# A change to a kernel

A Trainium2 kernel in Tile for eight cores. Each change is traced through the code before it is run; then its result is given, and at the end why.

## The inputs

From the reference program:

~~~python
kernel_name = 'mk_decoder_postln_d1_seqx_r4_af7456'
~~~

The reference program's inputs, by name, type and shape, before any split over the cores:

~~~text
x: bfloat16 [4, 512, 512]
ctx_1024: bfloat16 [4, 512, 256]
L0_attn_Wqkv_w: bfloat16 [4096, 512]
L0_attn_Wqkv_b: bfloat16 [4096]
L0_attn_lambda_q1: bfloat16 [128]
L0_attn_lambda_k1: bfloat16 [128]
L0_attn_lambda_q2: bfloat16 [128]
L0_attn_lambda_k2: bfloat16 [128]
L0_attn_subln_w: bfloat16 [256]
L0_attn_out_w: bfloat16 [512, 2048]
L0_attn_out_b: bfloat16 [512]
L0_xattn_in_proj_w: bfloat16 [512, 256]
L0_xattn_conv_w: bfloat16 [512, 1, 4]
L0_xattn_conv_b: bfloat16 [512]
L0_xattn_x_proj_w: bfloat16 [48, 512]
L0_xattn_dt_proj_w: bfloat16 [512, 16]
L0_xattn_dt_proj_b: bfloat16 [512]
L0_xattn_A_log: bfloat16 [512, 16]
L0_xattn_D: bfloat16 [512]
L0_ffn_sw1: bfloat16 [256, 512]
L0_ffn_swg: bfloat16 [256, 512]
L0_ffn_sw2: bfloat16 [512, 256]
L0_ffn_rw1: bfloat16 [16, 256, 128]
L0_ffn_rwg: bfloat16 [16, 256, 128]
L0_ffn_rw2: bfloat16 [16, 128, 256]
L0_ffn_Wg: bfloat16 [16, 512]
L0_ffn_Wdown: bfloat16 [128, 512]
L0_ffn_Wup: bfloat16 [512, 128]
L0_ffn_biases: bfloat16 [16]
~~~

## The kernel

This version passes the check below. Lines that stand in the diff are not repeated here, as marked.

~~~python
import math
import concourse.bass as bass
import concourse.tile as tile
# ... lines 4 to 11 stand in the diff
ET = mybir.EngineType
P = 128
LI = 0.8 - 0.6 * math.exp(-0.3)
EPS = 1e-5
SCALE = 128 ** -0.5
def input_shard_spec():
    b = ("core_a", "core_b")
    return {
        "x": (b, None, None),
        "ctx_1024": (b, None, None),
        "L0_attn_out_w": (None, "hbm"),
        "L0_xattn_dt_proj_w": ("hbm", None),
        "L0_xattn_dt_proj_b": ("hbm",),
        "L0_xattn_A_log": ("hbm", None),
        "L0_xattn_D": ("hbm",),
    }
def kernel(tc, ins, outs):
    nc = tc.nc
    out = outs[0]
    x, ctx = ins["x"], ins["ctx_1024"]
    Wqkv, bqkv = ins["L0_attn_Wqkv_w"], ins["L0_attn_Wqkv_b"]
    pid = nc.partition_id()
    hf = pid % 2
    oh = 1 - hf
    from contextlib import ExitStack
    st = ExitStack()
# ... lines 38 to 46 stand in the diff
        ipT = T([P, 2, 512], BF, "ipT")
        xpT = T([P, 4, 48], BF, "xpT")
        owT = T([P, 8, 512], BF, "owT")
        tr = nc.sync.dma_start_transpose
        ipw = ins["L0_xattn_in_proj_w"]
        xpw = ins["L0_xattn_x_proj_w"]
        tr(out=ctxT[:], in_=ctx[0])
        tr(out=ipT[:, :, 0:256], in_=ipw[bass.ds(hf * 256, 256), :])
        tr(out=ipT[:, :, 256:512], in_=ipw[bass.ds(oh * 256, 256), :])
        tr(out=xpT[:, 0:2, :], in_=xpw[:, bass.ds(hf * 256, 256)])
        tr(out=xpT[:, 2:4, :], in_=xpw[:, bass.ds(oh * 256, 256)])
        tr(out=xT[:], in_=x[0])
# ... lines 59 to 65 stand in the diff
        wgT = T([P, 4, 16], BF, "wgT")
        sw2T = T([P, 2, 512], BF, "sw2T")
        wuT = T([P, 1, 512], BF, "wuT")
# ... lines 69 to 83 stand in the diff
        ld(out=rows[0:8, :], in_=r2(bqkv[bass.ds(hf * 1024, 1024)]))
        ld(out=rows[8:12, :], in_=r2(bqkv[bass.ds(hf * 512 + 2048, 512)]))
        cb = ins["L0_xattn_conv_b"]
        ld(out=rows[12:14, :], in_=r2(cb[bass.ds(hf * 256, 256)]))
        ld(out=rows[14:16, :], in_=r2(cb[bass.ds(oh * 256, 256)]))
        ld(out=rows[16:18, :], in_=r2(ins["L0_xattn_dt_proj_b"][:]))
        ld(out=rows[18:20, :], in_=r2(ins["L0_xattn_D"][:]))
        ld(out=rows[20:22, :], in_=r2(ins["L0_attn_subln_w"][:]))
        cwt = T([P, 4, 4], BF, "cwt")
        cw = ins["L0_xattn_conv_w"].rearrange("d o k -> d (o k)")
        ld(out=cwt[:, 0:2, :], in_=cw[bass.ds(hf * 256, 256), :].rearrange("(t p) k -> p t k", p=P))
        ld(out=cwt[:, 2:4, :], in_=cw[bass.ds(oh * 256, 256), :].rearrange("(t p) k -> p t k", p=P))
        alog = T([P, 2, 16], BF, "alog")
        ld(out=alog[:], in_=ins["L0_xattn_A_log"].rearrange("(t p) n -> p t n", p=P))
        dtw = T([P, 2, 16], BF, "dtw")
        ld(out=dtw[:], in_=ins["L0_xattn_dt_proj_w"].rearrange("(t p) n -> p t n", p=P))
        bv = T([1, 512], BF, "bv")
        ld(out=bv[:], in_=bqkv[bass.ds(hf * 512 + 3072, 512)].unsqueeze(0))
# ... lines 102 to 138 stand in the diff
        pc = PM([P, 22], BF)
        nc.tensor.transpose(pc[:], rows[:], ident[0:22, 0:22])
        nc.vector.tensor_copy(cols[:], pc[:])
        dtwT = T([16, 2, P], BF, "dtwT")
        for t in range(2):
            pc = PM([16, P], BF)
            nc.tensor.transpose(pc[:], dtw[:, t, :], ident[:])
            nc.vector.tensor_copy(dtwT[:, t, :], pc[:])
        diagD = T([P, 2, P], BF, "diagD")
        for t in range(2):
# ... lines 149 to 162 stand in the diff
            nc.scalar.activation(u[:, t, :], pt[:], AF.Silu, bias=cols[:, 12 + t:13 + t])
        pt = PM([48, 512])
        for t in range(4):
            nc.tensor.matmul(pt[:], xpT[:, t, :], u[:, t, :], start=(t == 0), stop=(t == 3))
# ... lines 167 to 180 stand in the diff
            pt = PM()
            nc.tensor.matmul(pt[:], dtwT[:, t, :], xdbl[0:16, :], start=True, stop=True)
            nc.scalar.activation(dt_[:, t, :], pt[:], AF.Softplus, bias=cols[:, 16 + t:17 + t])
            nc.vector.tensor_tensor(du[:, t, :], dt_[:, t, :], u[:, t, :], op=ALU.mult)
        An = T([P, 2, 16], F32, "An")
        nc.scalar.activation(An[:], alog[:], AF.Exp)
        nc.vector.tensor_scalar(An[:], An[:], -1.0, None, op0=ALU.mult)
        lp = T([P, 2, P], F32, "lp")
        for k in range(2):
            nc.vector.tensor_tensor(lp[:, k, :], lamv[:, 2 * k, :], lamv[:, 2 * k + 1, :], op=ALU.mult)
        ls = T([P, 2], F32, "ls")
        nc.vector.reduce_sum(ls[:], lp[:], axis=AX.X)
        le = T([P, 2], F32, "le")
        nc.scalar.activation(le[:], ls[:], AF.Exp)
        lam = T([P, 2], F32, "lam")
# ... lines 196 to 209 stand in the diff
        for i in range(4):
            pt = PM()
            for c in range(4):
                nc.tensor.matmul(pt[:], xT[:, c, i * P:(i + 1) * P], wq[:, c, 1536:2048], start=(c == 0), stop=False)
# ... lines 214 to 223 stand in the diff
                n = 4 * g + k
# ... lines 225 to 265 stand in the diff
            W = (i + 1) * P
            mx = wk.tile([P, 8], BF, name="mx")
            for m in range(8):
                kk = 8 + (m // 4) * 2 + m % 2
                sp = ps.tile([P, 512], F32, name="sp")
                nc.tensor.matmul(sp[:, 0:W], qk[:, m, i * P:(i + 1) * P], qk[:, kk, 0:W], start=True, stop=False)
                nc.tensor.matmul(sp[:, i * P:W], ident[:], cmask[:], start=False, stop=True)
                nc.vector.reduce_max(mx[:, m:m + 1], sp[:, 0:W], axis=AX.X)
            pc = PM([8, P], BF)
            nc.tensor.transpose(pc[:], mx[:], ident[:])
            mT = wk.tile([8, P], BF, name="mT")
            nc.vector.tensor_copy(mT[:], pc[:])
            return mT
        def attn_fin(i, ost, ssq):
# ... lines 280 to 289 stand in the diff
                    nc.tensor.matmul(pt[:, hh, :], ost[:, hh, eb * P:(eb + 1) * P], dg[:, hh, :], start=True, stop=True)
                nc.vector.tensor_scalar(oT[:, eb], pt[:], subl[:, eb:eb + 1], None, op0=ALU.mult)
# ... lines 292 to 302 stand in the diff
                me = logical_to_physical_core_id(arm.logical)
                pe = logical_to_physical_core_id(arm.logical - r + (r ^ 1))
                pa = PhysicalAddress.from_phys(pe)
                cc.remote_dma(dst(r % 2), src(r % 2), remote_sem=sem, pid=pa.pnc, routing_id=pa.rid, dma_engine_mask=get_dma_mask_from_physical(me, pe))
        def send_tile(i):
            pair_send(lambda h: recvP[:, i, :], lambda h: psb[:, i, :], cc.sems[i])
            cc.wait_inc(cc.sems[i], 16, acquire=[recvP[:, i, :]])
        def send_y():
# ... lines 311 to 330 stand in the diff
            mv = wp.tile([P, 2], F32, name=nm + "mv")
            nc.vector.bn_aggr(mv[:], bs[:])
            rs = wp.tile([P, 1], F32, name=nm + "rs")
# ... lines 334 to 365 stand in the diff
        mvo = p2.tile([P, 2, 2], F32, name="mvo")
        rso = p2.tile([P, 2], F32, name="rso")
        nc.vector.tensor_copy(mvo[:], mvs[:, bass.ds(hf * 2, 2), :])
# ... lines 369 to 395 stand in the diff
                nc.tensor.matmul(pt[:, 0:16], x2T[:, c, s * P:(s + 1) * P], wgT[:, c, :], start=(c == 0), stop=(c == 3))
            pr = w2.tile([P, 16], F32, name="pr")
            nc.scalar.activation(pr[:], pt[:, 0:16], AF.Exp, scale=-1.0)
            nc.vector.tensor_scalar(pr[:], pr[:], 1.0, None, op0=ALU.add)
            nc.vector.reciprocal(pr[:], pr[:])
            sl = w2.tile([P, 16], F32, name="sl")
            nc.vector.tensor_tensor(sl[:], pr[:], gbias[:], op=ALU.add)
            m8 = w2.tile([P, 8], F32, name="m8")
            nc.vector.max(m8[:], sl[:])
            rp = w2.tile([P, 16], F32, name="rp")
            nc.vector.match_replace(out=rp[:], in_to_replace=m8[:], in_values=sl[:], imm_value=-1e30)
            nc.vector.tensor_tensor(rp[:], rp[:], sl[:], op=ALU.not_equal)
            nc.vector.tensor_tensor(pr[:], pr[:], rp[:], op=ALU.mult)
# ... lines 409 to 423 stand in the diff
            u_ = w2.tile([P, 2, 256], BF, name="u_", bufs=3)
            e = nc.gpsimd if k % 2 else nc.vector
            e.tensor_tensor(u_[:].rearrange("p a b -> p (a b)"), t_[:], r_[:], op=ALU.mult)
            return u_
        gp = pA.tile([P, 512], F32, name="gp", tag="g")
        hp = pA.tile([P, 512], F32, name="hp", tag="h")
        for blk in range(2):
            for c in range(4):
                nc.tensor.matmul(gp[:, blk * 256:(blk + 1) * 256], swgT[:, c, blk * P:(blk + 1) * P], x2T[:, c, :], start=(c == 0), stop=(c == 3))
            for c in range(4):
                nc.tensor.matmul(hp[:, blk * 256:(blk + 1) * 256], sw1T[:, c, blk * P:(blk + 1) * P], x2T[:, c, :], start=(c == 0), stop=(c == 3))
        u_ = glu(gp[:], hp[:], 0)
        for s in range(2):
            for blk in range(2):
                nc.tensor.matmul(pout[:, s, :], u_[:, blk, s * P:(s + 1) * P], sw2T[:, blk, :], start=(blk == 0), stop=False)
        for e in range(16):
            if e % 2 == 0:
# ... lines 441 to 447 stand in the diff
            for blk in range(2):
                sl_ = slice(e * 256 + blk * P, e * 256 + (blk + 1) * P)
                nc.tensor.matmul(gp[:, blk * 256:(blk + 1) * 256], rwgT[:, 0, sl_], xlT[:], start=True, stop=True)
                nc.tensor.matmul(hp[:, blk * 256:(blk + 1) * 256], rw1T[:, 0, sl_], xw[:, e % 2, :], start=True, stop=True)
            u_ = glu(gp[:], hp[:], e)
            for blk in range(2):
                nc.tensor.matmul(accT[:], rw2T[:, blk, e * P:(e + 1) * P], u_[:, blk, :], start=(e == 0 and blk == 0), stop=(e == 15 and blk == 1))
        aT = p2.tile([P, 256], BF, name="aT")
        nc.scalar.activation(aT[:], accT[:], AF.Copy)
        fin = p2.tile([P, 2, 512], F32, name="fin")
        res = p2.tile([P, 2, 512], BF, name="res")
        for s in range(2):
            nc.tensor.matmul(pout[:, s, :], aT[:, s * P:(s + 1) * P], wuT[:, 0, :], start=False, stop=True)
# ... lines 461 to 470 stand in the diff
~~~

## The check

Each version is built for the chip and then run in the instruction-level simulator with its race detector on. The run must end, and the outputs must be finite and agree with the reference within bounds. A version can fail by a data race, a semaphore race, a deadlock, NaN or inf, wrong values, a read of memory that it has not written, or a refusal by the build. The simulator fills memory that was never written with NaN and refuses most reads of bytes that still belong to an earlier tile. Tile gives a tile its slot at its first write; tiles of one tag take their slots in the order in which the code first writes them, while other ready work may be reordered; a deadlock over slots is found when the kernel is built.

## Change 1, to the kernel above

~~~diff
--- before.py
+++ after.py
@@ -4,8 +4,7 @@
 from concourse import mybir
 from concourse.libnrt import get_dma_mask_from_physical, logical_to_physical_core_id, PhysicalAddress
 from concourse.masks import make_identity, make_causal_mask
-from concourse.kernels.custom_comms.mesh import tile_mesh_allgather_device
-F32, BF = mybir.dt.float32, mybir.dt.bfloat16
+F32, BF, FH = mybir.dt.float32, mybir.dt.bfloat16, mybir.dt.float16
 AF = mybir.ActivationFunctionType
 ALU = mybir.AluOpType
 AX = mybir.AxisListType
@@ -38,9 +37,12 @@
     st2 = ExitStack()
     with st:
         cp = st.enter_context(tc.sbuf_pool(name="cp", bufs=1))
+        ph1 = ExitStack()
         dp = st.enter_context(tc.tile_pool(name="dp", bufs=1, space=bass.MemoryType.DRAM))
+        c1 = ph1.enter_context(tc.sbuf_pool(name="c1", bufs=1))
+        C1 = {"xT", "ctxT", "ipT", "xpT", "Bb", "Cb", "qk", "vt", "dt_", "du", "u", "lp", "lamv", "bv", "rows"}
         def T(shape, dt, name):
-            return cp.tile(shape, dt, name=name)
+            return (c1 if name in C1 else cp).tile(shape, dt, name=name, tag=name)
         xT = T([P, 4, 512], BF, "xT")
         wq = T([P, 4, 2048], BF, "wq")
         ctxT = T([P, 2, 512], BF, "ctxT")
@@ -59,7 +61,6 @@
         tr(out=wq[:, :, 0:1024], in_=Wqkv[bass.ds(hf * 1024, 1024), :])
         tr(out=wq[:, :, 1024:1536], in_=Wqkv[bass.ds(hf * 512 + 2048, 512), :])
         tr(out=wq[:, :, 1536:2048], in_=Wqkv[bass.ds(hf * 512 + 3072, 512), :])
-        tr(out=owT[:], in_=ins["L0_attn_out_w"][:, :])
         swgT = T([P, 4, 256], BF, "swgT")
         sw1T = T([P, 4, 256], BF, "sw1T")
         wdT = T([P, 4, 128], BF, "wdT")
@@ -69,15 +70,17 @@
         rwgT = T([P, 1, 4096], BF, "rwgT")
         rw1T = T([P, 1, 4096], BF, "rw1T")
         rw2T = T([P, 2, 2048], BF, "rw2T")
-        tr(out=swgT[:], in_=ins["L0_ffn_swg"][:, :])
-        tr(out=sw1T[:], in_=ins["L0_ffn_sw1"][:, :])
-        tr(out=wdT[:], in_=ins["L0_ffn_Wdown"][:, :])
-        tr(out=wgT[:], in_=ins["L0_ffn_Wg"][:, :])
-        tr(out=rwgT[:], in_=ins["L0_ffn_rwg"].rearrange("e h l -> (e h) l"))
-        tr(out=rw1T[:], in_=ins["L0_ffn_rw1"].rearrange("e h l -> (e h) l"))
-        tr(out=rw2T[:], in_=ins["L0_ffn_rw2"].rearrange("e l h -> (e l) h"))
-        tr(out=sw2T[:], in_=ins["L0_ffn_sw2"][:, :])
-        tr(out=wuT[:], in_=ins["L0_ffn_Wup"][:, :])
+        def late_loads():
+            tr(out=owT[:], in_=ins["L0_attn_out_w"][:, :])
+            tr(out=swgT[:], in_=ins["L0_ffn_swg"][:, :])
+            tr(out=sw1T[:], in_=ins["L0_ffn_sw1"][:, :])
+            tr(out=wdT[:], in_=ins["L0_ffn_Wdown"][:, :])
+            tr(out=wgT[:], in_=ins["L0_ffn_Wg"][:, :])
+            tr(out=rwgT[:], in_=ins["L0_ffn_rwg"].rearrange("e h l -> (e h) l"))
+            tr(out=rw1T[:], in_=ins["L0_ffn_rw1"].rearrange("e h l -> (e h) l"))
+            tr(out=rw2T[:], in_=ins["L0_ffn_rw2"].rearrange("e l h -> (e l) h"))
+            tr(out=sw2T[:], in_=ins["L0_ffn_sw2"][:, :])
+            tr(out=wuT[:], in_=ins["L0_ffn_Wup"][:, :])
         ld = nc.scalar.dma_start
         rows = T([22, P], BF, "rows")
         r2 = lambda ap: ap.rearrange("(a b) -> a b", b=P)
@@ -102,37 +105,37 @@
         lamv = T([P, 4, P], BF, "lamv")
         for k, nm in enumerate(("lambda_q1", "lambda_k1", "lambda_q2", "lambda_k2")):
             ld(out=lamv[:, k, :], in_=ins["L0_attn_" + nm][:].partition_broadcast(P))
-        outb = T([P, 512], BF, "outb")
-        ld(out=outb[:], in_=ins["L0_attn_out_b"][:].partition_broadcast(P))
+        outb = T([1, 512], BF, "outb")
+        ld(out=outb[:], in_=ins["L0_attn_out_b"][:].unsqueeze(0))
         gbias = T([P, 16], BF, "gbias")
         ld(out=gbias[:], in_=ins["L0_ffn_biases"][:].partition_broadcast(P))
-        xr = T([P, 4, 512], BF, "xr")
+        xr = c1.tile([P, 4, 512], BF, name="xr")
         ld(out=xr[:], in_=x[0].rearrange("(s p) d -> p s d", p=P))
+        nc.vector.tensor_scalar(outb[:], outb[:], 0.5, None, op0=ALU.mult)
         ident = T([P, P], BF, "ident")
         make_identity(nc, ident[:])
+        identh = T([P, P], FH, "identh")
+        nc.vector.tensor_copy(identh[:], ident[:])
         cmask = T([P, P], BF, "cmask")
         make_causal_mask(nc, cmask[:], mask_val=-1e30)
         epsc = T([P, 1], F32, "epsc")
         nc.vector.memset(epsc[:], EPS)
         onesr = T([1, P], BF, "onesr")
         nc.vector.memset(onesr[:], 1.0)
-        zr = T([1, 512], BF, "zr")
-        nc.vector.memset(zr[:], 0.0)
         sel16 = T([16, 16, P], BF, "sel16")
         nc.vector.tensor_copy(sel16[:], ident[0:16, 0:16].unsqueeze(2).to_broadcast([16, 16, P]))
         nsel = T([8, 8, P], BF, "nsel")
         nc.vector.tensor_scalar(nsel[:], sel16[0:8, 0:8, :], -1.0, None, op0=ALU.mult)
-        dgc = T([P, 4, 4, P], BF, "dgc")
+        pm = ph1.enter_context(tc.psum_pool(name="pm", bufs=2))
+        ps = ph1.enter_context(tc.psum_pool(name="ps", bufs=2))
+        po_ = ph1.enter_context(tc.psum_pool(name="po", bufs=3))
+        py = ph1.enter_context(tc.psum_pool(name="py", bufs=1))
+        wk = ph1.enter_context(tc.sbuf_pool(name="wk", bufs=2))
+        mb = ph1.enter_context(tc.sbuf_pool(name="mb", bufs=2))
+        dgc = mb.tile([P, 4, 4, P], BF, name="dgc", tag="dA")
         for t in range(4):
             for k in range(4):
                 nc.gpsimd.tensor_scalar(dgc[:, t, k, :], ident[:], cwt[:, t, k:k + 1], None, op0=ALU.mult)
-        ph1 = ExitStack()
-        pm = ph1.enter_context(tc.psum_pool(name="pm", bufs=2))
-        ps = ph1.enter_context(tc.psum_pool(name="ps", bufs=2))
-        po_ = ph1.enter_context(tc.psum_pool(name="po", bufs=1))
-        py = ph1.enter_context(tc.psum_pool(name="py", bufs=1))
-        wk = ph1.enter_context(tc.sbuf_pool(name="wk", bufs=2))
-        mb = ph1.enter_context(tc.sbuf_pool(name="mb", bufs=2))
         def PM(shape=(P, 512), dt=F32):
             return pm.tile(list(shape), dt, name="pmt", tag="pmt")
         cols = T([P, 22], F32, "cols")
@@ -149,14 +152,14 @@
             nc.vector.tensor_scalar(diagD[:, t, :], ident[:], cols[:, 18 + t:19 + t], None, op0=ALU.mult)
         subl = T([P, 2], F32, "subl")
         nc.vector.tensor_scalar(subl[:], cols[:, 20:22], 1.0 - LI, None, op0=ALU.mult)
-        xin = T([P, 4, 515], BF, "xin")
+        xin = mb.tile([P, 4, 515], FH, name="xin", tag="dA")
         nc.vector.memset(xin[:, :, 0:3], 0.0)
-        u = T([P, 4, 512], BF, "u")
+        u = T([P, 4, 512], FH, "u")
         for t in range(4):
             pt = PM()
             for c in range(2):
                 nc.tensor.matmul(pt[:], ipT[:, c, t * P:(t + 1) * P], ctxT[:, c, :], start=(c == 0), stop=(c == 1))
-            nc.vector.tensor_copy(xin[:, t, 3:515], pt[:])
+            nc.scalar.activation(xin[:, t, 3:515], pt[:], AF.Copy)
             pt = PM()
             for k in range(4):
                 nc.tensor.matmul(pt[:], dgc[:, t, k, :], xin[:, t, k:k + 512], start=(k == 0), stop=(k == 3))
@@ -167,14 +170,13 @@
         xdbl = T([48, 512], BF, "xdbl")
         nc.vector.tensor_copy(xdbl[:], pt[:])
         bcd = dp.tile([32, 512], BF, name="bcd")
-        nc.scalar.dma_start(out=bcd[:], in_=xdbl[16:48, :])
-        BC = []
-        for g in range(4):
-            bt = mb.tile([P, 4, 512], BF, name="Bt", bufs=3)
-            ct = mb.tile([P, 4, 512], BF, name="Ct", bufs=2)
-            nc.gpsimd.dma_start(out=bt[:], in_=bcd[4 * g:4 * g + 4, :].partition_broadcast(P))
-            nc.gpsimd.dma_start(out=ct[:], in_=bcd[16 + 4 * g:20 + 4 * g, :].partition_broadcast(P))
-            BC.append((bt, ct))
+        nc.sync.dma_start(out=bcd[:], in_=xdbl[16:48, :])
+        Bb = T([P, 16, 512], BF, "Bb")
+        Cb = T([P, 16, 512], BF, "Cb")
+        for lo, hi in ((0, 2), (2, 4), (4, 8), (8, 12), (12, 16)):
+            nc.sync.dma_start(out=Bb[:, lo:hi, :], in_=bcd[lo:hi, :].partition_broadcast(P))
+            nc.sync.dma_start(out=Cb[:, lo:hi, :], in_=bcd[16 + lo:16 + hi, :].partition_broadcast(P))
+        late_loads()
         dt_ = T([P, 2, 512], F32, "dt_")
         du = T([P, 2, 512], BF, "du")
         for t in range(2):
@@ -196,14 +198,14 @@
         nc.vector.memset(lam[:, 0:1], 1.0)
         nc.vector.tensor_tensor(lam[:, 1:2], le[:, 1:2], le[:, 0:1], op=ALU.subtract)
         nc.vector.tensor_scalar(lam[:, 1:2], lam[:, 1:2], -LI, None, op0=ALU.add)
-        qk = T([P, 12, 512], BF, "qk")
-        vt = T([P, 4, 2, 260], BF, "vt")
+        qk = T([P, 12, 512], FH, "qk")
+        vt = T([P, 4, 2, 260], FH, "vt")
         nc.gpsimd.memset(vt[:, :, :, 256:257], 1.0)
         for m in range(12):
             pt = PM()
             for c in range(4):
                 nc.tensor.matmul(pt[:], wq[:, c, m * P:(m + 1) * P], xT[:, c, :], start=(c == 0), stop=(c == 3))
-            if m % 2:
+            if m % 3 != 2:
                 nc.scalar.activation(qk[:, m, :], pt[:], AF.Identity, bias=cols[:, m:m + 1])
             else:
                 nc.vector.tensor_scalar(qk[:, m, :], pt[:], cols[:, m:m + 1], None, op0=ALU.add)
@@ -214,10 +216,10 @@
             nc.tensor.matmul(pt[:], onesr[:], bv[:], start=False, stop=True)
             nc.scalar.activation(vt[:, i, :, 0:256], pt[:].rearrange("p (g e) -> p g e", g=2), AF.Identity)
         yps = {}
-        ysb = T([P, 2, 2, 256], BF, "ysb")
+        ysb = T([P, 2, 2, 256], FH, "ysb")
         def mamba_chunk(t, g):
             if g == 0:
-                yps[t] = py.tile([P, 512], F32, name="yps%d" % t)
+                yps[t] = py.tile([P, 512], F32, name="yps")
                 nc.tensor.matmul(yps[t][:], diagD[:, t, :], u[:, t, :], start=True, stop=False)
             dA = mb.tile([P, 4, 512], F32, name="dA")
             for k in range(4):
@@ -225,41 +227,42 @@
                 nc.scalar.activation(dA[:, k, :], dt_[:, t, :], AF.Exp, scale=An[:, t, n:n + 1])
             nc.gpsimd.memset(dA[:, :, 0:1], 0.0)
             dB = mb.tile([P, 4, 512], BF, name="dB")
-            nc.gpsimd.tensor_tensor(dB[:], BC[g][0][:], du[:, t, :].unsqueeze(1).to_broadcast([P, 4, 512]), op=ALU.mult)
-            h = mb.tile([P, 4, 512], BF, name="h")
+            nc.gpsimd.tensor_tensor(dB[:], Bb[:, 4 * g:4 * g + 4, :], du[:, t, :].unsqueeze(1).to_broadcast([P, 4, 512]), op=ALU.mult)
+            h = mb.tile([P, 4, 512], BF, name="h", bufs=3)
             nc.vector.tensor_tensor_scan(h[:].rearrange("p a b -> p (a b)"), dA[:].rearrange("p a b -> p (a b)"), dB[:].rearrange("p a b -> p (a b)"), 0.0, op0=ALU.mult, op1=ALU.add)
-            hC = mb.tile([P, 4, 512], BF, name="hC")
+            hC = h
             e = nc.gpsimd if g % 2 else nc.vector
-            e.tensor_tensor(hC[:], h[:], BC[g][1][:], op=ALU.mult)
+            e.tensor_tensor(hC[:], h[:], Cb[:, 4 * g:4 * g + 4, :], op=ALU.mult)
             for k in range(4):
                 nc.tensor.matmul(yps[t][:], ident[:], hC[:, k, :], start=False, stop=(g == 3 and k == 3))
             if g == 3:
                 nc.vector.tensor_copy(ysb[:, :, t, :], yps[t][:].rearrange("p (h l) -> p h l", h=2))
-        psb = T([P, 4, 512], BF, "psb")
+        psb = T([P, 4, 512], FH, "psb")
         def attn_head(i, hh, ost, ssq, mT):
             g = hh // 2
             W = (i + 1) * P
-            po = po_.tile([P, 2, 512], F32, name="po")
+            pj = []
             for j in range(2):
                 m = hh * 2 + j
                 kk = 8 + g * 2 + j
                 sp = ps.tile([P, 512], F32, name="sp")
+                nc.tensor.matmul(sp[:, 0:W].rearrange("p (a b) -> p a b", b=P), nsel[:, m, :], mT[:].unsqueeze(1).to_broadcast([8, i + 1, P]), start=True, stop=False)
                 for jj in range(i + 1):
-                    o_ = sp[:, jj * P:(jj + 1) * P]
-                    nc.tensor.matmul(o_, qk[:, kk, jj * P:(jj + 1) * P], qk[:, m, i * P:(i + 1) * P], start=True, stop=False)
-                    if jj == i:
-                        nc.tensor.matmul(o_, cmask[:], ident[:], start=False, stop=False)
-                    nc.tensor.matmul(o_, nsel[:, m, :], mT[:], start=False, stop=True)
-                pT = wk.tile([P, 512], BF, name="pT", bufs=3)
+                    nc.tensor.matmul(sp[:, jj * P:(jj + 1) * P], qk[:, kk, jj * P:(jj + 1) * P], qk[:, m, i * P:(i + 1) * P], start=False, stop=False)
+                nc.tensor.matmul(sp[:, i * P:W], cmask[:], ident[:], start=False, stop=True)
+                pT = wk.tile([P, 512], FH, name="pT", bufs=3)
                 nc.scalar.activation(pT[:, 0:W], sp[:, 0:W], AF.Exp, scale=SCALE)
+                po = po_.tile([P, 512], F32, name="po")
+                pj.append(po)
                 for jj in range(i + 1):
-                    nc.tensor.matmul(po[:, j, 0:257], pT[:, jj * P:(jj + 1) * P], vt[:, jj, g, 0:257], start=(jj == 0), stop=(jj == i))
+                    nc.tensor.matmul(po[:, 0:257], pT[:, jj * P:(jj + 1) * P], vt[:, jj, g, 0:257], start=(jj == 0), stop=(jj == i))
             rr = wk.tile([P, 2], F32, name="rr")
-            nc.vector.reciprocal(rr[:], po[:, :, 256])
+            for j in range(2):
+                nc.vector.reciprocal(rr[:, j:j + 1], pj[j][:, 256:257])
             nc.vector.tensor_tensor(rr[:], rr[:], lam[:], op=ALU.mult)
             t1 = wk.tile([P, 256], F32, name="t1")
-            nc.scalar.activation(t1[:], po[:, 0, 0:256], AF.Copy, scale=rr[:, 0:1])
-            nc.vector.scalar_tensor_tensor(ost[:, hh, :], po[:, 1, 0:256], rr[:, 1:2], t1[:], op0=ALU.mult, op1=ALU.add)
+            nc.scalar.activation(t1[:], pj[0][:, 0:256], AF.Copy, scale=rr[:, 0:1])
+            nc.vector.scalar_tensor_tensor(ost[:, hh, :], pj[1][:, 0:256], rr[:, 1:2], t1[:], op0=ALU.mult, op1=ALU.add)
             jk = wk.tile([P, 256], BF, name="jk")
             nc.scalar.activation(jk[:], ost[:, hh, :], AF.Square, accum_out=ssq[:, hh:hh + 1])
         def attn_max(i):
@@ -280,10 +283,10 @@
             rst = wk.tile([P, 4], F32, name="rst")
             nc.scalar.activation(rst[:], ssq[:], AF.Ln, scale=1.0 / 256, bias=epsc[:])
             nc.scalar.activation(rst[:], rst[:], AF.Exp, scale=-0.5)
-            dg = wk.tile([P, 4, P], BF, name="dg")
+            dg = wk.tile([P, 4, P], FH, name="dg")
             for hh in range(4):
                 nc.vector.tensor_scalar(dg[:, hh, :], ident[:], rst[:, hh:hh + 1], None, op0=ALU.mult)
-            oT = wk.tile([P, 2, 4, P], BF, name="oT")
+            oT = wk.tile([P, 2, 4, P], FH, name="oT")
             for eb in range(2):
                 pt = PM([P, 4, P])
                 for hh in range(4):
@@ -292,11 +295,13 @@
             pt = PM()
             for hh in range(4):
                 for eb in range(2):
-                    nc.tensor.matmul(pt[:], oT[:, eb, hh, :], owT[:, hh * 2 + eb, :], start=(hh + eb == 0), stop=(hh == 3 and eb == 1))
+                    nc.tensor.matmul(pt[:], oT[:, eb, hh, :], owT[:, hh * 2 + eb, :], start=(hh + eb == 0), stop=False)
+            nc.tensor.matmul(pt[:], onesr[:], outb[:], start=False, stop=True)
             nc.scalar.activation(psb[:, i, :], pt[:], AF.Copy)
-        recvP = T([P, 4, 512], BF, "recvP")
-        yfull = T([P, 4, 256], BF, "yfull")
-        cc = st2.enter_context(tc.collective(replica_groups=[list(range(8))], shared_outs=[recvP[:], yfull[:]], sems=5, alternate_barrier_sems=True))
+        recvP = T([P, 4, 512], FH, "recvP")
+        yfull = T([P, 4, 256], FH, "yfull")
+        gat = dp.tile([8, 2, P, 512], BF, name="gat")
+        cc = st2.enter_context(tc.collective(replica_groups=[list(range(8))], shared_outs=[recvP[:], yfull[:], gat[:]], sems=7, alternate_barrier_sems=True))
         def pair_send(dst, src, sem):
             for arm in tc.SwitchCoreId([ET.Pool], n=128):
                 r = arm.logical % 8
@@ -311,20 +316,6 @@
             pair_send(lambda h: yfull[:, 2 * h:2 * h + 2, :], lambda h: ysb[:, 1 - h], cc.sems[4])
             cc.wait_inc(cc.sems[4], 16, acquire=[yfull[:]])
             nc.vector.tensor_copy(yfull[:, bass.ds(hf * 2, 2), :], ysb[:, bass.ds(hf, 1), :, :].rearrange("p a t l -> p (a t) l"))
-        chunks = [(t, g) for g in range(4) for t in range(2)]
-        ci = 0
-        for i in (3, 1, 2, 0):
-            mamba_chunk(*chunks[ci]); ci += 1
-            mT = attn_max(i)
-            ost = wk.tile([P, 4, 256], BF, name="ost")
-            ssq = wk.tile([P, 4], F32, name="ssq")
-            for hh in range(4):
-                if hh == 2:
-                    mamba_chunk(*chunks[ci]); ci += 1
-                attn_head(i, hh, ost, ssq, mT)
-            attn_fin(i, ost, ssq)
-            send_tile(i)
-        send_y()
         def ln_stats(src, wp, nm):
             bs = wp.tile([P, 6], F32, name=nm + "bs")
             nc.vector.bn_stats(bs[:], src)
@@ -334,32 +325,54 @@
             nc.scalar.activation(rs[:], mv[:, 1:2], AF.Ln, bias=epsc[:])
             nc.scalar.activation(rs[:], rs[:], AF.Exp, scale=-0.5)
             return mv, rs
+        late = cp.tile([P, 4, 1024], F32, name="late", tag="wq")
+        pre, x1h, sg = late[:, :, 0:512], late[:, :, 512:768], late[:, :, 768:1024]
+        mvs = T([P, 4, 2], F32, "mvs")
+        rss = T([P, 4], F32, "rss")
+        def pre_tile(i):
+            nc.gpsimd.tensor_tensor(pre[:, i, :], xr[:, i, :], psb[:, i, :], op=ALU.add)
+        def ln1_tile(i):
+            nc.vector.tensor_tensor(pre[:, i, :], pre[:, i, :], recvP[:, i, :], op=ALU.add)
+            bs = wk.tile([P, 6], F32, name="l1bs")
+            nc.vector.bn_stats(bs[:], pre[:, i, :])
+            nc.vector.bn_aggr(mvs[:, i, :], bs[:])
+            nc.scalar.activation(rss[:, i:i + 1], mvs[:, i, 1:2], AF.Ln, bias=epsc[:])
+            nc.scalar.activation(rss[:, i:i + 1], rss[:, i:i + 1], AF.Exp, scale=-0.5)
+            nc.vector.tensor_scalar(x1h[:, i, :], pre[:, i, bass.ds(hf * 256, 256)], mvs[:, i, 0:1], rss[:, i:i + 1], op0=ALU.subtract, op1=ALU.mult)
+            nc.scalar.activation(sg[:, i, :], x1h[:, i, :], AF.Exp, scale=-1.0)
+            nc.vector.tensor_scalar(sg[:, i, :], sg[:, i, :], 1.0, None, op0=ALU.add)
+            nc.vector.reciprocal(sg[:, i, :], sg[:, i, :])
+            nc.gpsimd.tensor_tensor(sg[:, i, :], sg[:, i, :], x1h[:, i, :], op=ALU.mult)
+        chunks = [(t, g) for t in range(2) for g in range(4)]
+        ci = 0
+        order = (3, 1, 2, 0)
+        mts = {}
+        mts[3] = attn_max(3)
+        for oi, i in enumerate(order):
+            mamba_chunk(*chunks[ci]); ci += 1
+            mT = mts[i]
+            ost = wk.tile([P, 4, 256], FH, name="ost")
+            ssq = wk.tile([P, 4], F32, name="ssq")
+            for hh in range(4):
+                if hh == 2:
+                    if oi < 3:
+                        mts[order[oi + 1]] = attn_max(order[oi + 1])
+                    mamba_chunk(*chunks[ci]); ci += 1
+                    if oi > 0:
+                        ln1_tile(order[oi - 1])
+                attn_head(i, hh, ost, ssq, mT)
+            if oi == 3:
+                send_y()
+            attn_fin(i, ost, ssq)
+            pre_tile(i)
+            send_tile(i)
+        ln1_tile(order[3])
         ph1.close()
         p2 = st.enter_context(tc.sbuf_pool(name="p2", bufs=1))
         w2 = st.enter_context(tc.sbuf_pool(name="w2", bufs=2))
         pA = st.enter_context(tc.psum_pool(name="pA", bufs=2))
         pB = st.enter_context(tc.psum_pool(name="pB", bufs=1))
-        pre = p2.tile([P, 4, 512], F32, name="pre")
-        nc.vector.tensor_tensor(pre[:], xr[:], outb[:].unsqueeze(1).to_broadcast([P, 4, 512]), op=ALU.add)
-        own = p2.tile([P, 4, 512], BF, name="own")
-        mvs = p2.tile([P, 4, 2], F32, name="mvs")
-        rss = p2.tile([P, 4], F32, name="rss")
-        x1h = p2.tile([P, 4, 256], F32, name="x1h")
-        for i in (3, 1, 2, 0):
-            nc.vector.tensor_tensor(own[:, i, :], psb[:, i, :], recvP[:, i, :], op=ALU.add)
-            nc.vector.tensor_tensor(pre[:, i, :], pre[:, i, :], own[:, i, :], op=ALU.add)
-            bs = w2.tile([P, 6], F32, name="l1bs")
-            nc.vector.bn_stats(bs[:], pre[:, i, :])
-            nc.vector.bn_aggr(mvs[:, i, :], bs[:])
-            nc.scalar.activation(rss[:, i:i + 1], mvs[:, i, 1:2], AF.Ln, bias=epsc[:])
-            nc.scalar.activation(rss[:, i:i + 1], rss[:, i:i + 1], AF.Exp, scale=-0.5)
-            nc.vector.tensor_scalar(x1h[:, i, :], pre[:, i, bass.ds(hf * 256, 256)], mvs[:, i, 0:1], rss[:, i:i + 1], op0=ALU.subtract, op1=ALU.mult)
-        sg = p2.tile([P, 4, 256], F32, name="sg")
-        nc.scalar.activation(sg[:], x1h[:], AF.Exp, scale=-1.0)
-        nc.vector.tensor_scalar(sg[:], sg[:], 1.0, None, op0=ALU.add)
-        nc.vector.reciprocal(sg[:], sg[:])
-        nc.vector.tensor_tensor(sg[:], sg[:], x1h[:], op=ALU.mult)
-        gg = p2.tile([P, 4, 256], BF, name="gg")
+        gg = p2.tile([P, 4, 256], FH, name="gg")
         nc.vector.tensor_tensor(gg[:], sg[:], yfull[:], op=ALU.mult)
         x1o = p2.tile([P, 2, 512], F32, name="x1o")
         yf = p2.tile([P, 2, 512], F32, name="yf")
@@ -369,27 +382,27 @@
         nc.vector.tensor_copy(rso[:], rss[:, bass.ds(hf * 2, 2)])
         for s in range(2):
             nc.vector.tensor_scalar(x1o[:, s, :], pre[:, bass.ds(hf * 2 + s, 1), :].rearrange("p a b -> p (a b)"), mvo[:, s, 0:1], rso[:, s:s + 1], op0=ALU.subtract, op1=ALU.mult)
-            pt = pA.tile([P, 4, P], BF, name="tp", tag="g")
-            for c in range(4):
-                nc.tensor.transpose(pt[:, c, :], gg[:, c, s * P:(s + 1) * P], ident[:])
+            pt = pA.tile([P, 4, P], FH, name="tp", tag="g")
+            for c in range(4):
+                nc.tensor.transpose(pt[:, c, :], gg[:, c, s * P:(s + 1) * P], identh[:])
             nc.vector.tensor_tensor(yf[:, s, :], pt[:].rearrange("p a b -> p (a b)"), x1o[:, s, :], op=ALU.add)
         x2 = p2.tile([P, 2, 512], F32, name="x2")
-        x2b = p2.tile([P, 2, 512], BF, name="x2b")
-        x2T = p2.tile([P, 4, 256], BF, name="x2T")
+        x2b = p2.tile([P, 2, 512], FH, name="x2b")
+        x2T = p2.tile([P, 4, 256], FH, name="x2T")
         for s in range(2):
             mv, rs = ln_stats(yf[:, s, :], w2, "l2")
             nc.vector.tensor_scalar(x2[:, s, :], yf[:, s, :], mv[:, 0:1], rs[:], op0=ALU.subtract, op1=ALU.mult)
             nc.scalar.activation(x2b[:, s, :], x2[:, s, :], AF.Copy)
-            pt = pA.tile([P, 4, P], BF, name="tp", tag="g")
-            for c in range(4):
-                nc.tensor.transpose(pt[:, c, :], x2b[:, s, c * P:(c + 1) * P], ident[:])
+            pt = pA.tile([P, 4, P], FH, name="tp", tag="g")
+            for c in range(4):
+                nc.tensor.transpose(pt[:, c, :], x2b[:, s, c * P:(c + 1) * P], identh[:])
             nc.vector.tensor_copy(x2T[:, :, s * P:(s + 1) * P], pt[:])
-        xlT = p2.tile([P, 256], BF, name="xlT")
+        xlT = p2.tile([P, 256], FH, name="xlT")
         pt = pA.tile([P, 512], F32, name="pxl", tag="g")
         for c in range(4):
             nc.tensor.matmul(pt[:, 0:256], wdT[:, c, :], x2T[:, c, :], start=(c == 0), stop=(c == 3))
         nc.scalar.activation(xlT[:], pt[:, 0:256], AF.Copy)
-        wT = p2.tile([16, 256], BF, name="wT")
+        wT = p2.tile([16, 256], FH, name="wT")
         for s in range(2):
             pt = pB.tile([P, 512], F32, name="pg", tag="bc")
             for c in range(4):
@@ -409,15 +422,15 @@
             sm_ = w2.tile([P, 1], F32, name="sm_")
             nc.vector.reduce_sum(sm_[:], pr[:], axis=AX.X)
             nc.vector.reciprocal(sm_[:], sm_[:])
-            wb = w2.tile([P, 16], BF, name="wb")
+            wb = w2.tile([P, 16], FH, name="wb")
             nc.vector.tensor_scalar(wb[:], pr[:], sm_[:], 2.5, op0=ALU.mult, op1=ALU.mult)
-            pw = pB.tile([16, P], BF, name="pw", tag="bc")
-            nc.tensor.transpose(pw[:], wb[:], ident[:])
+            pw = pB.tile([16, P], FH, name="pw", tag="bc")
+            nc.tensor.transpose(pw[:], wb[:], identh[:])
             nc.vector.tensor_copy(wT[:, s * P:(s + 1) * P], pw[:])
         pout = pB.tile([P, 2, 512], F32, name="pout")
         accT = pB.tile([P, 256], F32, name="accT")
         def glu(gp, hp, k):
-            r_ = w2.tile([P, 512], BF, name="r_", bufs=3)
+            r_ = w2.tile([P, 512], FH, name="r_", bufs=3)
             nc.scalar.activation(r_[:], gp, AF.Relu)
             t_ = w2.tile([P, 512], BF, name="t_", bufs=3)
             nc.vector.tensor_tensor(t_[:], hp, r_[:], op=ALU.mult)
@@ -441,7 +454,7 @@
                 bc = pB.tile([P, 2, 256], F32, name="bc", tag="bc")
                 for k in range(2):
                     nc.tensor.matmul(bc[:, k, :], sel16[:, e + k, :], wT[:], start=True, stop=True)
-                xw = w2.tile([P, 2, 256], BF, name="xw")
+                xw = w2.tile([P, 2, 256], FH, name="xw")
                 nc.vector.tensor_tensor(xw[:], bc[:], xlT[:].unsqueeze(1).to_broadcast([P, 2, 256]), op=ALU.mult)
             gp = pA.tile([P, 512], F32, name="gp", tag="g")
             hp = pA.tile([P, 512], F32, name="hp", tag="h")
@@ -461,10 +474,21 @@
             nc.vector.tensor_tensor(fin[:, s, :], pout[:, s, :], x2[:, s, :], op=ALU.add)
             mv, rs = ln_stats(fin[:, s, :], w2, "l3")
             nc.vector.tensor_scalar(res[:, s, :], fin[:, s, :], mv[:, 0:1], rs[:], op0=ALU.subtract, op1=ALU.mult)
+            for arm in tc.SwitchCoreId([ET.Pool], n=128):
+                r = arm.logical % 8
+                if r:
+                    me = logical_to_physical_core_id(arm.logical)
+                    pe = logical_to_physical_core_id(arm.logical - r)
+                    pa = PhysicalAddress.from_phys(pe)
+                    cc.remote_dma(gat[r, s], res[:, s, :], remote_sem=cc.sems[5 + s], pid=pa.pnc, routing_id=pa.rid, dma_engine_mask=get_dma_mask_from_physical(me, pe))
+        of = out.rearrange("b t d -> (b t) d")
+        for arm in tc.SwitchCoreId([ET.Pool, ET.SP, ET.Activation], n=128):
+            r = arm.logical % 8
+            if r == 0:
+                me = logical_to_physical_core_id(arm.logical)
+                tot = sum(bin(get_dma_mask_from_physical(logical_to_physical_core_id(arm.logical + k), me)).count("1") for k in range(1, 8))
+                for s in range(2):
+                    nc.sync.dma_start(out=of[s * P:(s + 1) * P, :], in_=res[:, s, :])
+                    cc.wait_inc(cc.sems[5 + s], tot, acquire=[gat[:, s]])
+                    nc.scalar.dma_start(out=of[256:, :].rearrange("(r s p) d -> s r p d", s=2, p=P)[s], in_=gat[1:, s])
         st2.close()
-        every = p2.tile([P, 8, 1024], BF, name="every")
-        tile_mesh_allgather_device(tc, every[:], res[:].rearrange("p a b -> p (a b)"), "R p f -> S p R f", replica_groups=[list(range(8))])
-        of = out.rearrange("b t d -> (b t) d")
-        for r in range(8):
-            eng = nc.sync if r % 2 else nc.scalar
-            eng.dma_start(out=of[r * 256:(r + 1) * 256, :].rearrange("(s p) d -> p s d", p=P), in_=every[:, r, :].rearrange("p (s d) -> p s d", s=2))
~~~

### Trace

1. Hunks, in order:
- Imports: the mesh allgather goes, `FH` arrives.
- Pools: `c1` opens in `ph1`, and `T` routes names by `C1` with `tag=name`.
- FFN/`owT` transposes move into `late_loads()`.
- `outb` becomes [1,512], halved; `xr` moves to `c1`; `identh` is new, `zr` goes.
- `dgc` and `xin` share tag `dA` of `mb`; `po` has bufs=3.
- `Bb`/`Cb` replace the `BC` tiles, loaded on sync.
- `qk, vt, ysb, psb, pT, dg, oT, ost, recvP, yfull, u` become fp16.
- One `yps` tag; `h` gets 3 buffers and `hC = h`.
- Heads: one wide max-subtract matmul per bank, two `po` tiles.
- `sems=7`, DRAM tile `gat`; `late` takes tag `wq`.
- LN1 moves into the loop; chunk order becomes t-major.
- Phase 2 goes to fp16; the final gather goes by remote DMA to rank 0, which alone stores.

2. PSUM. `pm` 2, `ps` 2, `po` 3 × [P,512] F32 (2 KiB each), `py` 1: 8 banks. The old split was 2+2+2+2. Does `yps[1]` overlap `yps[0]`? `chunks = [(t, g) for t in range(2) for g in range(4)]`: chunks 0 to 3 are t=0, ending with the copy to `ysb[:, :, 0, :]`; chunk 4 writes `yps[1]` first. The copy depends on nothing from t=1, so one slot suffices.

3. SBUF in phase 1, bytes per partition.
- `cp`: `wq` 16384, `owT` 8192, `swgT`+`sw1T` 4096, `wdT` 1024, `wgT` 128, `sw2T` 2048, `wuT` 1024, three routed weights 24576; subtotal 57472.
- Then `cwt, alog, dtw` 160, `outb` 1024, `gbias` 32, `ident, identh, cmask` 768, `epsc` 32, `onesr` 256, `sel16` 4096, `nsel` 2048, `cols` 96, `dtwT` and `diagD` 1024, `subl` 32, `xdbl` 1024, `An` 128, `ls, le, lam` 96, `ysb` 2048, `psb` 4096, `recvP` 4096, `yfull` 2048, `mvs, rss` 64; total 80640.
- `c1`: `xT` 4096, `ctxT` 2048, `ipT` 2048, `xpT` 384, `Bb`+`Cb` 32768, `qk` 12288, `vt` 4160, `dt_` 4096, `du` 2048, `u` 4096, `lp, lamv, bv` 3072, `rows` 256, `xr` 4096; total 75456.
- `wk`: 7072 × 2 + 3 × 1024 = 17216.
- `mb`: `dA` 16384, `dB` 8192, `h` 12288 = 36864.
Sum 210176. The Trainium skill's SBUF page leaves about 208 KiB on trn2, so about 2,700 bytes remain. It fits, narrowly.

4. Tag `dA`: `dgc` (4096) and `xin` (4120) take the two 8192-byte slots; the first `dA` needs `dgc` released, whose last reads are the conv matmuls, complete before `dt_` can exist. No cycle. `h` in place: the scan writes `h`, the multiply reads and rewrites it at the same addresses, then matmuls read it.

5. Tag `wq`: `late` is first written by `pre_tile(3)`. The last `wq` reads are the `vt` matmuls `wq[:, c, 1536:2048]`, already written earlier in the code. `late` is [P,4,1024] F32 = 16384, equal to `wq`. Views 0:512, 512:768, 768:1024 are disjoint. All four rows are filled by `ln1_tile` for 3, 1, 2 in the loop and 0 after it, before `gg` and `x1o` read them.

6. Could `c1` close on a live tile? After `ph1.close()` the code reads `late`, `mvs`, `rss`, `yfull`, weights, `sel16`, `onesr`, `gbias` and the identities: all `cp`. `xr` is read only in `pre_tile`, before the close.

7. Scores. `nsel[:, m, :]` [8,128] against `mT` broadcast to [8,i+1,128] writes all W columns with `start=True`. For i=3, W=512, one bank. Each later `jj` matmul has `start=False` and adds onto set bits; the mask lands on columns 384:512. For i=0 W=128 with one `jj`. The PSUM page's accumulation rule gives the intended sums, and only one group opens in the bank. The two `po` tiles are separate banks; column 256 of each holds the row sum.

8. Types. Transposes of `gg`, `x2b`, `wb` use fp16 input, output and `identh`. Matmuls mixing bf16 and fp16, such as `diagD` with `u` or `owT` with `oT`, keep fp32 output. The Trainium skill does not list such a mix as forbidden. Exponentials are near 1 at most, since the row maximum is subtracted, so fp16 `pT` does not overflow; LN outputs are small. GpSimd's new operands `xr`, `psb`, `pre`, `sg`, `x1h` are SBUF, so no PSUM rule is touched.

9. Bias. Does removing `outb` from `pre` lose it? Each core of a pair adds `onesr`ᵀ × 0.5·`outb` into `psb`; `pre` = `xr` + own `psb` + `recvP` holds it once. The halving is written before `attn_fin` reads.

10. Loop. oi=0, i=3: chunks 0 and 1, `attn_max(1)` at hh=2, then send 3. oi=1: chunks 2 and 3, `ln1_tile(3)` after `cc.wait_inc(cc.sems[3], 16, acquire=[recvP[:, 3, :]])`. oi=3: chunks 6 and 7, so `ysb` is complete, then `send_y`, then tile 0. Both cores of a pair take sends 3, 1, 2, y, 0 in the same order, so no cross wait. `mT` holds at most two live tiles in two slots.

11. Loads. `bcd` is written and read on sync; the dependency is carried by the tile, not the queue. Pieces 0:2, 2:4, 4:8, 8:12, 12:16 cover all 16 rows of `Bb` and `Cb`. `late_loads()` writes every weight before phase 2 and before `attn_fin` reads `owT`.

12. Gather. Ranks 1 to 7 write `gat[r, s]`, [128,512], raising `cc.sems[5 + s]`. Could rank 0's wait be met early? Senders use mask(sender, root); `tot` adds the bit counts of mask(root+k, root) for k=1..7, the same calls. The sum demands every engine's increment, and s=0 and s=1 have separate semaphores. If all masks are full the target is 112. `gat[0]` is unwritten, and the store reads only `gat[1:, s]`.

13. Store. `of[256:, :]` rearranged as (7,2,128) gives row r·256 + s·128 + p, the former layout; rank 0 stores its own `res` for rows 0 to 255. The acquire precedes the read of `gat`, and `st2.close()` now follows it. The former code stored on all ranks; whether another rank's `out` is compared is not in the printed lines. That stays an open exposure rather than a shown fault.

14. Weighing: no certain failure was found. The riskiest new access is the read of `gat[1:, s]`, closed by `cc.wait_inc(cc.sems[5 + s], tot, acquire=[gat[:, s]])`. Remaining doubts are rank-0-only output and the margin of about 2,700 bytes. The forecast is that the version passes.

Verdict before the run: it passes the check (chance of passing: 72 in 100).

### Result

The version passed the check.

## Why change 1 passed

A near version deadlocked:

~~~text
concourse.bass_interp.DeadlockException: Deadlock detected!
Core 0, ins I-2057, BassTilePoolBoundary (release boundary of pool c1) from kernel.py::370 deadlocked waiting for instruction I-2085, InstTensorScalarPtr from kernel.py::384 to complete in instruction I-2057
Core 0, ins I-2057, BassTilePoolBoundary (release boundary of pool c1) from kernel.py::370 deadlocked waiting for instruction I-2071, InstTensorTensor from kernel.py::376 to complete in instruction I-2057
Core 0, ins I-2057, BassTilePoolBoundary (release boundary of pool c1) from kernel.py::370 deadlocked waiting for instruction I-2078, InstTensorScalarPtr from kernel.py::384 to complete in instruction I-2057
[cut]
~~~

From that version to this one:

~~~diff
--- before.py
+++ after.py
@@ -41,5 +41,5 @@
         dp = st.enter_context(tc.tile_pool(name="dp", bufs=1, space=bass.MemoryType.DRAM))
         c1 = ph1.enter_context(tc.sbuf_pool(name="c1", bufs=1))
-        C1 = {"xT", "wq", "ctxT", "ipT", "xpT", "Bb", "Cb", "qk", "vt", "dt_", "du", "u", "lp", "lamv", "bv", "rows"}
+        C1 = {"xT", "ctxT", "ipT", "xpT", "Bb", "Cb", "qk", "vt", "dt_", "du", "u", "lp", "lamv", "bv", "rows"}
         def T(shape, dt, name):
             return (c1 if name in C1 else cp).tile(shape, dt, name=name, tag=name)
@@ -326,5 +326,5 @@
             nc.scalar.activation(rs[:], rs[:], AF.Exp, scale=-0.5)
             return mv, rs
-        late = c1.tile([P, 4, 1024], F32, name="late", tag="wq")
+        late = cp.tile([P, 4, 1024], F32, name="late", tag="wq")
         pre, x1h, sg = late[:, :, 0:512], late[:, :, 512:768], late[:, :, 768:1024]
         mvs = T([P, 4, 2], F32, "mvs")
~~~

It holds because the tile read across `ph1.close()` now lives in a pool that outlives it. The easiest break was `late`. Its views `pre` and `sg` are read after the close by `nc.vector.tensor_tensor(gg[:], sg[:], yfull[:], op=ALU.mult)` and by the two trips of the `x1o` `tensor_scalar`. `late = cp.tile([P, 4, 1024], F32, name="late", tag="wq")` keeps it in `cp`, so the release of `c1` need not wait for those reads.

In the near version `late` and `wq` were in `c1`. The message has I-2057, "release boundary of pool c1", waiting for I-2071, an InstTensorTensor (likely the `gg` multiply), and for I-2078 and I-2085, two InstTensorScalarPtr of one line (likely `x1o` for s=0 and s=1). These are written after the close and could not run before the boundary. Likely the return edge is that `gg` and `x1o` belong to `p2`, opened after it; the cut message does not print it.

The rule comes from the code and the message: a pool's release boundary waits for every access of its tiles, so none may stand behind that boundary. Taking "wq" out of `C1` keeps `late` on the slot of `wq`. A separate 16384-byte slot would exceed the about 2,700 bytes left (not run).

The trace in hindsight. The forecast was right. Step 6 decided it: it asked "Could `c1` close on a live tile?" and placed `late` in `cp`, the point on which the near version differs. Step 5 supports it with the shared 16384-byte slot.

Step 6 has two false items: it lists "onesr" and, within "the identities", `ident` among the reads after the close. The printed phase-2 lines never read `onesr`, whose last use is in `attn_fin`, and of the identities they read only `identh`. The step also leaves out `epsc`, which `ln_stats` reads after the close, and `gat`, which lies in `dp`. All of these tiles are in `cp` or `dp`, which stay open, so the conclusion stands.

Step 3 recounts to 210176 bytes and a margin of about 2,700. Step 12's 112 is 7 × 16 under its stated condition.

The pass settles, for this check, the mixed bf16 and fp16 operands of step 8, the rank-0-only store of step 13 and the margin. It does not settle the mixed operands or the rank-0-only store for a chip.

To carry over. When a change moves tiles into a pool that closes partway through the kernel, list every access written after the close, writes as well as reads and those through views, and confirm that each tile belongs to a pool that stays open.
